# A change to a kernel

A Trainium2 kernel in raw Bass. Each change is traced through the code before it is run; then its result is given, and at the end why.

## The inputs

From the reference program:

~~~python
kernel_name = 'mk_flamingo_gated_d2_seqx_r4_7173f2'
~~~

The reference program's inputs, by name, type and shape:

~~~text
x: float32 [16, 128, 256]
ctx_1024: float32 [16, 128, 256]
mask_Bx1xS2_bk0: bool [16, 1, 128]
g_xattn: float32 [2]
g_ffn: float32 [2]
L0_ffn_Wg: float32 [256, 8]
L0_ffn_W_in: float32 [8, 256, 1024]
L0_ffn_W_out: float32 [8, 512, 256]
L1_xattn_Wq: float32 [256, 256]
L1_xattn_bq: float32 [256]
L1_xattn_Wk: float32 [256, 256]
L1_xattn_bk: float32 [256]
L1_xattn_Wv: float32 [256, 256]
L1_xattn_bv: float32 [256]
L1_ffn_gate_w: float32 [8, 256]
L1_ffn_w1: float32 [8, 256, 1024]
L1_ffn_w2: float32 [8, 1024, 256]
~~~

## The kernel

This version passes the check below. Parts that the changes do not touch are left out, as marked.

~~~python
import math
from contextlib import ExitStack
import numpy as np
import concourse.bass as bass
from concourse import mybir
ALU = mybir.AluOpType
ACT = mybir.ActivationFunctionType
AX = mybir.AxisListType
F32 = mybir.dt.float32
F32R = mybir.dt.float32r
BF16 = mybir.dt.bfloat16
F16 = mybir.dt.float16
# ... lines 13 to 15 left out
P = 128
NB, S, D = 16, 128, 256
T = NB * S
DC = D // P
E, K = 8, 2
QB = 4
NQ = NB // QB
# ... lines 23 to 26 left out
CAP = math.ceil(K * T / E * 1.25)
CT = CAP // P
# ... lines 29 to 33 left out
NA = max(TILES0, 2 * PAIRS1)
# ... lines 35 to 39 left out
PIECES = 4
# ... lines 41 to 58 left out
MAP_BLOCKS = 2
# ... lines 60 to 79 left out
def build(nc, x, ctxt, mask, g_xattn, g_ffn, wg0, w_in, w_out, wq, bq, wk, bk, wvT, wv, bvc, bv, wg1T, w1, w2, cf_d, out):
    with ExitStack() as ctx:
        def sb(name, shape, dt=F32):
            return ctx.enter_context(nc.sbuf_tensor(name, shape, dt))
        def sem(name):
            return ctx.enter_context(nc.semaphore(name))
# ... lines 86 to 94 left out
        vv = sb("vv", [P, NB, D])
        xn = sb("xn", [P, 2, QB, D])
        xT = sb("xT", [P, DC, QN])
        h1 = flat(cT_all[:, :, :])[:, 0:GROUPS * 512]
# ... lines 99 to 103 left out
        hhi, hlo = (sb(n, [P, FB0 * CAP], F32R) for n in ("hhi", "hlo"))
        mask_at = flat(cx[:, 0:QB, :]).bitcast(BF16)
        qT = flat(cx[:, 2 * QB:3 * QB, :]).rearrange("p (c n) -> p c n", c=DC)
# ... lines 107 to 113 stand in the diff
        bqbk = sb("bqbk", [P, DC])
        q_bias = sb("q_bias", [P, DC])
# ... lines 116 to 122 stand in the diff
        tg = sb("tg", [P, 4])
        tg2 = sb("tg2", [P, 1])
        sums = sb("sums", [P, 2, QB])
# ... lines 126 to 163 left out
        def context_at(q):
            return cT_all[:, :, q * QN:(q + 1) * QN]
# ... lines 166 to 173 left out
        PA, PB, PC, PD = psum("PA"), psum("PB"), psum("PC"), psum("PD")
# ... lines 175 to 177 left out
        wvg_psum = PA[:, 0, 0:(DC + 1) * E]
        def c(name):
            return cf[:, CF[name][0]:CF[name][1]]
        ident, decay = c("ident"), c("decay")
        before, ones_b = (cb[:, a:b] for a, b in (CB["before"], CB["ones"]))
# ... lines 183 to 198 left out
        def yk(q, k):
            return ((ys[:, 0:QB, :], ys[:, QB:2 * QB, :]),
                    (xg[:, 2 * CT - QB:2 * CT, :], ring[:, 0:QB * D].rearrange("p (b d) -> p b d", b=QB)))[q % 2][k]
        cf_in, cb_ready, g_in, small_in, mask_in = (sem(n) for n in (
            "cf_in", "cb_ready", "g_in", "small_in", "mask_in"))
        x_in = [sem(f"x_in{q}") for q in range(NQ)]
        ctx_in = [sem(f"ctx_in{q}") for q in range(NQ)]
        zero_ready, zero_out = sem("zero_ready"), sem("zero_out")
        sq_ready, ret_done, ret_used = sem("sq_ready"), sem("ret_done"), sem("ret_used")
        evac_ready, evac_done = sem("evac_ready"), sem("evac_done")
        v_ready = sem("v_ready")
        a_done, row_read = sem("a_done"), sem("row_read")
        wv_in, wg_ready, x1_ready, vg_done, vg_ready = (sem(n) for n in (
            "wv_in", "wg_ready", "x1_ready", "vg_done", "vg_ready"))
        var_ready, sd_ready = sem("var_ready"), sem("sd_ready")
        mean_ready, square_ready = sem("mean_ready"), sem("square_ready")
        ln_ready, root2_ready = sem("ln_ready"), sem("root2_ready")
# ... lines 216 to 227 left out
        win_in, wout_in = [[sem(f"{n}{layer}") for layer in (0, 1)] for n in ("win_in", "wout_in")]
        win_hi, win_lo, wout_hi, wout_lo = [[sem(f"{n}{layer}") for layer in (0, 1)] for n in (
            "win_hi", "win_lo", "wout_hi", "wout_lo")]
        g0_in = [sem(f"g0_in{s}") for s in range(2 * CT)]
        s0_out = [sem(f"s0_out{s}") for s in range(2 * CT)]
        xt0_done, xt0_hi, xt0_lo, hid0_done, gelu_done, hid0_used, h0_hi, h0_lo = (sem(n) for n in (
            "xt0_done", "xt0_hi", "xt0_lo", "hid0_done", "gelu_done", "hid0_used", "h0_hi", "h0_lo"))
        y0_done, y0_evac, ys0_free = sem("y0_done"), sem("y0_evac"), sem("ys0_free")
# ... lines 236 to 252 left out
        EV1 = {at: k + 1 for k, at in enumerate((
            ("cT", 0), ("v", 0), ("xT", 0), ("s", 0), ("w", 0), ("xT", 1), ("xT", 2), ("xT", 3), ("wv", 0),
            ("cT", 1), ("v", 1), ("cT", 2), ("cT", 3), ("v", 2), ("v", 3)))}
# ... lines 256 to 262 stand in the diff
            return context_at(NQ - 1) if q % 2 else xT[:, :, :]
# ... lines 264 to 270 stand in the diff
                if 0 <= q < NQ:
                    EV2[n, q] = len(EV2) + 1
        VAR, COEF, XN = {}, {}, {}
# ... lines 274 to 292 left out
        def piece_in(w, n):
# ... lines 294 to 300 left out
        def y1_at(par, t):
            return (PC, PD)[par][:, t, :]
# ... lines 303 to 308 left out
        def _(sp):
            for q in range(NQ):
                sp.dma_start(xs[:, q * QB:(q + 1) * QB, :],
                             x[q * QB:(q + 1) * QB].rearrange("b p d -> p b d")).then_inc(x_in[q], 16)
                if q == 0:
                    sp.dma_start(cf[:, :], cf_d).then_inc(cf_in, 16)
                sp.dma_start(cx[:, q * QB:(q + 1) * QB, :],
                             ctxt[q * QB:(q + 1) * QB].rearrange("b p d -> p b d")).then_inc(ctx_in[q], 16)
                if q == 0:
# ... lines 318 to 324 stand in the diff
                    for n, w in enumerate((wg0, wg1T)):
                        sp.dma_start(wg[:, n, :, 0:E], w.rearrange("(c p) e -> p c e", p=P)).then_inc(small_in, 16)
            sp.dma_start(wv_rows, wv.rearrange("(c p) d -> p c d", p=P)).then_inc(wv_in, 16)
            sp.dma_start(mask8[:, :], mask.rearrange("b o s -> (b o s)").partition_broadcast(P)).then_inc(mask_in, 16)
            def load(layer, wanted, first):
                src, n = ((w_in_v, w_out_v), (w1_v, w2_v))[layer][1 - first], (DC, (FB0, FB1)[layer])[1 - first]
                dst = raw[:, 0:WIN] if first else raw[:, WIN:WIN + (WOUT0, WOUT1)[layer]]
                sp.dma_start(dst.rearrange("p (c f) -> p c f", c=n), src[wanted])\
                    .then_inc((win_in if first else wout_in)[layer], 16)
            load(0, 0, False)
            sp.wait_ge(zero_ready, 1)
            for n in range(K * NQ):
                sp.dma_start(tiles(y_rows, n * QN, QB), ys[:, 0:QB, :]).then_inc(zero_out, 16)
            for q in range(NQ):
                if q == NQ - 1:
                    sp.wait_ge(ret_done, NQ)
                    load(0, 0, True)
                sp.wait_ge(xn_ready, XN[1, q])
                sp.dma_start(tiles(xn_rows[0], q * QN, QB), xn[:, q % 2]).then_inc(xn_out0[q % 2], 16)
            sp.wait_ge(xt0_done, PAIRS)
            for e in range(1, E):
                for hi, lo, first in ((win_hi[0], win_lo[0], True), (wout_hi[0], wout_lo[0], False)):
                    sp.wait_ge(hi, 2 * e)
                    sp.wait_ge(lo, 2 * e)
                    load(0, e, first)
            def fetch(q):
                for k in range(K):
                    sp.dma_start(yk(q, k), tiles(y_rows, k * T + q * QN, QB)).then_inc(y_in[q], 16)
            for hi, lo, first in ((win_hi[0], win_lo[0], True), (wout_hi[0], wout_lo[0], False)):
                sp.wait_ge(hi, 2 * E)
                sp.wait_ge(lo, 2 * E)
                load(1, 0, first)
            for s in range(2 * CT):
                sp.wait_ge(s0_out[s], 16 * E // 2)
            for q in range(NQ):
                if q >= 2:
                    sp.wait_ge(yk_used, q - 1)
                fetch(q)
            for q in range(NQ):
                sp.wait_ge(pv_used, q + 1)
                sp.dma_start(tiles(out, q * QN, QB), xs[:, q * QB:(q + 1) * QB, :]).then_inc(base_out, 16)
                if q == NQ - 1:
                    sp.wait_ge(gate_rows_ready, 1)
                    sp.dma_start(tiles(xn_rows[1], 0, NB)[:, :, D:DG], gate_rows[:, :, :]).then_inc(gate_out, 16)
                sp.wait_ge(xn_ready, XN[3, q])
                sp.dma_start(tiles(xn_rows[1], q * QN, QB)[:, :, 0:D], xn[:, xn3(q)]).then_inc(xn_out1[xn3(q)], 16)
            sp.wait_ge(tab_ready, 1)
            with sp.Fori(0, PAIRS1) as j:
                changes = sp.value_load(tabi[0:1, TAB_LANDED, bass.ds(j, 1)], min_val=0, max_val=16 * (E + 1))
                with sp.If(changes > 0):
# ... lines 375 to 377 left out
                    for hi, lo, first in ((win_hi[1], win_lo[1], True), (wout_hi[1], wout_lo[1], False)):
                        sp.wait_ge(hi, need)
                        sp.wait_ge(lo, need)
                        load(1, e, first)
        @block.gpsimd
        def _(pool):
            pool.memset(ys[:, 0:QB, :], 0.0).then_inc(zero_ready, 1)
            for t in range(NQ):
# ... lines 386 to 390 left out
                if t == 0:
                    pool.wait_ge(cf_in, 16)
                    pool.wait_ge(small_in, 16 * 9)
                    pool.tensor_tensor(bqbk[:, :], bqk[:, 0, :], bqk[:, 1, :], ALU.mult).then_inc(wide_ready, 1)
                    for k in range(DC):
                        pool.tensor_tensor(bv_wide[:, k, :], c("ones"), bqk[:, 2, k:k + 1].broadcast_to([P, P]),
                                           ALU.mult).then_inc(wide_ready, 1)
            def value_bias(n):
                pool.wait_ge(evac_done, EV1["v", n // QB])
                ins = pool.tensor_tensor(vv[:, n, :], vv[:, n, :], bvb[:, :], ALU.add)
                if n % QB == QB - 1:
                    ins.then_inc(v_ready, 1)
            def gather0(e, behind=None):
                for t in range(CT):
                    s = (e % 2) * CT + t
                    if behind is not None:
                        pool.wait_ge(hid0_done, behind * STEPS0 + t + 2)
                    pool.indirect_dma_start(xg[:, s, :], None, xn_rows[0].ap(), bass.IndirectOffsetOnAxis(
                        ap=row_x[:, e % E * CT + t:e % E * CT + t + 1], axis=0)).then_inc(g0_in[s], 16)
                    if behind in (0, 1) and t < QB:
                        value_bias(behind * QB + t)
            def scatter0(e):
                for t in range(CT):
                    s = (e % 2) * CT + t
                    pool.wait_ge(y0_evac, 2 + e * CT + t + 1)
                    pool.indirect_dma_start(y_rows.ap(), bass.IndirectOffsetOnAxis(
                        ap=row_y[:, e * CT + t:e * CT + t + 1], axis=0), ys[:, s, :], None).then_inc(s0_out[s], 16)
                    if e >= 1:
                        pool.wait_ge(s0_out[s - CT if s >= CT else s + CT], 16 * ((e + 1) // 2))
                        pool.sem_inc(ys0_free, 1)
# ... lines 421 to 432 left out
            def share(q):
                pool.wait_ge(y_in[q], 32)
                n = q * QB + QB - 1
                rows = [yk(q, k)[:, QB - 1, :] for k in range(K)]
                for k in range(K):
                    ins = pool.tensor_tensor(rows[k], rows[k], gates[:, k * NB + n:k * NB + n + 1]
                                             .broadcast_to([P, D]), ALU.mult)
                for k in range(K):
                    ins.then_inc(pool_chain, 1)
                    pool.wait_ge(pool_chain, (q - 1) * K + k + 1)
# ... lines 443 to 449 stand in the diff
            early, last = slice(0, NB - QB), slice(NB - QB, NB)
            pool.wait_ge(chosen_ready, 1)
            pool.tensor_tensor(rr[:, 0, early], top[:, early, 1], top[:, early, 0], ALU.subtract)\
# ... lines 453 to 475 left out
            def gate1(p):
                for j in (2 * p, 2 * p + 1):
# ... lines 478 to 483 left out
                    pool.tensor_tensor(at, at, at_row[:, D:D + 1], ALU.add).then_inc(slot_gate_ready, 1)
# ... lines 485 to 519 left out
        def _(act):
# ... lines 521 to 533 left out
            def normalise(n, q, dst):
                act.wait_ge(coef_ready, COEF[n, q])
                for b in range(QB):
                    ins = act.activation(dst[:, b, :], xs[:, q * QB + b, :], ACT.Identity,
                                         scale=rstd[:, place(n, q), b:b + 1], bias=nmr[:, place(n, q), b:b + 1])
                ins.then_inc(xn_ready if n else xn0_ready, 1)
            def context_out(q):
                act.wait_ge(evac_ready, EV1["cT", q])
                act.activation(context_at(q), turned_at(q)[:, :, :], ACT.Copy).then_inc(evac_done, 1)
            def sums_out():
                act.wait_ge(evac_ready, EV1["s", 0])
                act.activation(flat(wg_mean[:, :, :]), wg_sum, ACT.Copy, scale=-1.0 / D).then_inc(evac_done, 1)
            def weights_out():
                act.wait_ge(evac_ready, EV1["w", 0])
                for k in range(DC):
                    act.activation(wqkT[:, k, :], PD[:, 1 - k, 0:D], ACT.Copy)
                    act.activation(q_bias[:, k:k + 1], q_bias_psum[k], ACT.Copy)
                    act.activation(wg[:, 1, k, E:E + 1], key_bias_psum[k], ACT.Copy, scale=SCALE)
                act.activation(row_term[:, :], row_term_psum, ACT.Copy, scale=SCALE).then_inc(evac_done, 1)
            def values_out(q):
                act.wait_ge(evac_ready, EV1["v", q])
                act.activation(flat(vv[:, q * QB:(q + 1) * QB, :]), flat(values_at(q)[:, :, :]), ACT.Copy)\
                    .then_inc(evac_done, 1)
            def rows_out(q):
                act.wait_ge(evac_ready, EV1["xT", q])
# ... lines 559 to 565 stand in the diff
                normalise(1, q, xn[:, q % 2])
            root(0, 0)
            normalise(0, 0, xn0[0])
            context_out(0)
# ... lines 570 to 592 left out
            def win0(e, k):
                act.wait_ge(win_in[0], e * 16 + 16)
                act.activation(whi[:, k * 2 * F0:(k + 1) * 2 * F0], raw[:, k * 2 * F0:(k + 1) * 2 * F0], ACT.Copy)\
                    .then_inc(win_hi[0], 1)
            def wout0(e, k):
                act.wait_ge(wout_in[0], e * 16 + 16)
                act.activation(whi[:, wout_half(k)], raw[:, wout_half(k)], ACT.Copy).then_inc(wout_hi[0], 1)
# ... lines 600 to 602 left out
            def hid0(e, first=False):
                for s in range(STEPS0 + 1):
# ... lines 605 to 611 left out
                    if s >= 1:
                        act.wait_ge(hid0_used, e * STEPS0 + s + 2)
                        act.activation(hid_at(hhi, s - 1), ga[:, (s - 1) % 4, :], ACT.Copy).then_inc(h0_hi, 1)
                    if s in (2, 4) and not first:
                        wout0(e, s // 2 - 1)
            def evac0(par, e, tiles_now):
                for t in tiles_now:
                    act.wait_ge(y0_done, e * CT + t + 1)
                    act.wait_ge(ys0_free, e * CT + t + 1)
                    act.activation(ys[:, par * CT + t, :], PD[:, (par * CT + t) % 2, 0:D], ACT.Copy)\
                        .then_inc(y0_evac, 1)
# ... lines 623 to 637 left out
            act.sem_inc(y0_evac, 2)
# ... lines 639 to 643 left out
            with act.Fori(0, E // 2 - 1) as i:
                for par in (1, 0):
                    e = i * 2 + 2 - par
# ... lines 647 to 661 stand in the diff
            def queries_out(q):
                act.wait_ge(evac2_ready, EV2["qT", q])
                for k in range(DC):
                    ins = act.activation(qT[:, k, :], PB[:, k, :], ACT.Identity, bias=q_bias[:, k:k + 1])
                ins.then_inc(evac2_done, 1)
            def exponents(q):
                act.wait_ge(sc_ready, q + 1)
                for b in range(QB):
                    ins = act.activation(prb[:, b, :], scores_at(q)[:, b * S:(b + 1) * S], ACT.Exp,
                                         bias=att[:, q % 2, 1, b:b + 1], scale=SCALE,
                                         accum_out=att[:, q % 2, 2, b:b + 1])
                ins.then_inc(exp_done, 1)
            def shares_turned(q):
                act.wait_ge(evac2_ready, EV2["pT", q])
                act.activation(pT[:, :, :], PA[:, 1, :].rearrange("p (b s) -> p b s", b=QB), ACT.Copy)\
                    .then_inc(evac2_done, 1)
            def last_norm(q):
# ... lines 679 to 684 stand in the diff
                rows_turned(t)
                if t >= 1:
                    exponents(t - 1)
# ... lines 688 to 702 left out
            def row_sums(q):
# ... lines 704 to 706 left out
                act.activation(mv[:, m, :, 0], sums[:, n - 1, :], ACT.Copy, scale=-1.0 / D).then_inc(mean_ready, 1)
                act.wait_ge(mean_ready, n)
                for b in range(QB):
                    ins = act.activation(junk[:, b, :], xs[:, q * QB + b, :], ACT.Square,
                                         bias=mv[:, m, b, 0:1], accum_out=mv[:, m, b, 1:2])
                ins.then_inc(square_ready, 1)
# ... lines 713 to 722 left out
            for b in range(QB):
                ins = act.activation(rr[:, 1, early + b:early + b + 1], rr[:, 0, early + b:early + b + 1], ACT.Exp,
# ... lines 725 to 805 left out
        def _(dve):
            links = [0]
            def link(ins):
                links[0] += 1
                ins.then_inc(chain, 1)
                dve.wait_ge(chain, links[0])
            def norm_stats(n, q):
                for b in range(QB):
                    ins = dve.bn_stats(stats[:, b, :], xs[:, q * QB + b, :])
                link(ins)
                for b in range(QB):
                    ins = dve.bn_aggr(mv[:, place(n, q), b, :], stats[:, b, :])
# ... lines 818 to 824 left out
            def best_two(src, tiles):
                for b in tiles:
                    ins = dve.max(top[:, b, :], src[:, b, :])
                link(ins)
                for b in tiles:
                    ins = dve.max_index(topi[:, b, :], top[:, b, :], src[:, b, :])
# ... lines 831 to 879 left out
            link(dve.tensor_copy(cb[:, :], cf[:, CF["before"][0]:CF["ones"][1]]))
# ... lines 881 to 891 left out
            def one_hots(layer):
# ... lines 893 to 898 left out
                dve.sem_inc(cum_ready, 1)
# ... lines 900 to 913 left out
            def turned_slots(layer):
# ... lines 915 to 917 left out
                dve.sem_inc(rows_ready, 1)
            slot, real = (PD[:, 0, 128 + n * NA:128 + (n + 1) * NA] for n in range(MAP_BLOCKS))
            def maps(layer, high_slot):
                dve.tensor_tensor(oha, high_slot.unsqueeze(2).broadcast_to([P, NG, NA]),
                                  c("iota_a").unsqueeze(1).broadcast_to([P, NG, NA]), ALU.is_equal)\
# ... lines 923 to 926 left out
                for n in range(MAP_PARTS):
                    at = slice(n * NG // MAP_PARTS, (n + 1) * NG // MAP_PARTS)
                    dve.tensor_tensor(ohb[:, at, :], smi[:, 1, at].unsqueeze(2).broadcast_to([P, NG // MAP_PARTS, P]),
                                      c("iota").unsqueeze(1).broadcast_to([P, NG // MAP_PARTS, P]), ALU.is_equal)\
                        .then_inc(map_ready, 1)
# ... lines 932 to 938 stand in the diff
            pick()
            link(dve.tensor_scalar(sm[:, 1, :], smi[:, 0, :], float(CAP), float(64), ALU.is_ge, ALU.mult))
            link(dve.scalar_tensor_tensor(sm[:, 2, :], eidx[:, :], float(CT), smi[:, 2, :], ALU.mult, ALU.add))
            link(dve.tensor_tensor(sm[:, 3, :], sm[:, 1, :], sm[:, 2, :], ALU.add))
            dve.wait_ge(zero_out, 16 * K * NQ)
            maps(0, sm[:, 3, :])
            link(dve.tensor_tensor(lg[:, :, :], lg[:, :, :], top[:, :, 0:1].broadcast_to([P, NB, E]), ALU.subtract))
            of_token = root_of(1)
            link(dve.tensor_tensor(lg[:, :, :], lg[:, :, :], of_token.unsqueeze(2).broadcast_to([P, NB, E]), ALU.mult))
            link(dve.tensor_tensor(rr[:, 0, :], top[:, :, 1], top[:, :, 0], ALU.subtract))
            link(dve.tensor_tensor(rr[:, 0, :], rr[:, 0, :], of_token, ALU.mult))
            dve.sem_inc(e_arg, 1)
            value_gates(0)
# ... lines 952 to 957 left out
            dve.sem_inc(target0_ready, 1)
            def gates0():
# ... lines 960 to 964 left out
                for k, p in enumerate((rr[:, 3, :], rr[:, 1, :])):
                    ins = dve.tensor_tensor(sm[:, 5, k * NB:(k + 1) * NB], p, sm[:, 4, k * NB:(k + 1) * NB], ALU.mult)
# ... lines 967 to 971 left out
                for k in range(K):
                    ins = dve.tensor_tensor(gates[:, k * NB:(k + 1) * NB], sm[:, 5, k * NB:(k + 1) * NB],
# ... lines 974 to 1017 left out
            dve.sem_inc(h0_lo, 4)
            dve.sem_inc(ys0_free, 2 * CT)
# ... lines 1020 to 1022 left out
            dve.sem_inc(hid0_used, 2)
# ... lines 1024 to 1036 left out
            def split1(before_it, hi_done, done, piece, now=range(PIECES)):
                for n in now:
                    dve.wait_ge(hi_done, before_it + n + 1)
                    low(piece(wlo, n), piece(raw, n), piece(whi, n)).then_inc(done, 1)
            def combine(q):
                dve.wait_ge(y_in[q], 32)
                for k in range(K):
                    for b in range(QB - 1 if q else QB):
                        n = q * QB + b
                        ins = dve.scalar_tensor_tensor(xs[:, n, :], yk(q, k)[:, b, :],
                                                       gates[:, k * NB + n:k * NB + n + 1], xs[:, n, :],
                                                       ALU.mult, ALU.add)
                    link(ins)
                if q:
# ... lines 1051 to 1062 stand in the diff
                quad = slice(q * QB, (q + 1) * QB)
                link(dve.tensor_tensor(lg[:, quad, :], logits[:, quad, 0:E],
                                       sd[:, place(2, q), :].unsqueeze(2).broadcast_to([P, QB, E]), ALU.mult))
                link(dve.tensor_tensor(part_lg[:, :, :], mixed[:, quad, :],
                                       att[:, q % 2, 3, :].unsqueeze(2).broadcast_to([P, QB, E]), ALU.mult))
                dve.sem_inc(lg_used, 1)
                link(dve.tensor_tensor(lg[:, quad, :], lg[:, quad, :], part_lg[:, :, :], ALU.add))
            def attended(q):
                dve.wait_ge(pv_done, q + 1)
                for b in range(QB):
                    xb = xs[:, q * QB + b, :]
                    n = q - NQ + 2
                    ins = dve.scalar_tensor_tensor(xb, PC[:, b // 2, (b % 2) * D:(b % 2 + 1) * D],
                                                   att[:, q % 2, 3, b:b + 1], xb, ALU.mult, ALU.add,
                                                   accum_out=sums[:, n, b:b + 1] if n >= 0 else None)
                link(ins)
                dve.sem_inc(pv_used, 1)
            def row_terms(q):
# ... lines 1081 to 1083 left out
                dve.sem_inc(row_read, 1)
            def highest(q):
# ... lines 1086 to 1088 left out
                link(dve.scalar_tensor_tensor(of[:, 5, :], of[:, 0, :], SCALE, of[:, 4, :], ALU.mult, ALU.add))
                link(dve.scalar_tensor_tensor(of[:, 1, :], of[:, 5, :], -1.0, of[:, 4, :], ALU.mult, ALU.add))
                dve.sem_inc(sc_ready, 1)
# ... lines 1092 to 1095 left out
            def chosen(q):
                best_two(lg, range(q * QB, (q + 1) * QB))
            def joined(q):
# ... lines 1099 to 1115 stand in the diff
                highest(t)
                if t >= 1:
                    shares(t - 1)
# ... lines 1119 to 1132 left out
            dve.sem_inc(chosen_ready, 1)
# ... lines 1134 to 1254 left out
        def _(pe):
            def turn(src, dst=PB):
                for k in range(DC):
                    for b in range(QB):
                        mm = pe.transpose(dst[:, k, b * P:(b + 1) * P], src[:, b, k * P:(k + 1) * P], ident)
                return mm
            def product(dst, lhs, rhs):
                for k, (a, b) in enumerate(zip(lhs, rhs)):
                    mm = pe.matmul(dst, a, b, start=(k == 0), stop=(k == len(lhs) - 1))
                return mm
            def router(layer, q):
# ... lines 1266 to 1273 left out
                for b in range(QB):
                    mm = product(dst[:, b * wide:(b + 1) * wide], [src[:, k, b * P:(b + 1) * P] for k in range(DC)],
# ... lines 1276 to 1283 left out
            def retention(q):
# ... lines 1285 to 1289 left out
                for n in range(2):
                    mm = pe.matmul(retained_at(q)[:, n, :], decay, flat(cx2[:, q % 2, 2 * n:2 * n + 2, :]), start=True, stop=True)
# ... lines 1292 to 1294 left out
            def weights(k):
# ... lines 1296 to 1300 left out
                else:
                    pe.wait_ge(evac_done, EV1["s", 0])
                product(q_bias_psum[k], [w_k[:, m, at] for m in range(DC)], [bqk[:, 0, m:m + 1] for m in range(DC)])
                product(key_bias_psum[k], [w_q[:, m, at] for m in range(DC)], [bqk[:, 1, m:m + 1] for m in range(DC)])
                mm = product(PD[:, 1 - k, 0:D], [w_q[:, m, at] for m in range(DC)], [w_k[:, m, :] for m in range(DC)])
                if k == DC - 1:
                    mm.then_inc(evac_ready, 1)
            def value_weights():
# ... lines 1309 to 1315 left out
                product(wvg_psum[:, DC * E:(DC + 1) * E], [bv_wide[:, m, :] for m in range(DC)],
                        [wg[:, 1, m, 0:E] for m in range(DC)]).then_inc(evac_ready, 1)
            def context(q):
                pe.wait_ge(ctx_in[q], 16)
                if q >= 1:
                    pe.wait_ge(evac_done, EV1["xT", NQ - 1] if q == 1 else EV1["v", 1])
                turn(cx[:, q * QB:(q + 1) * QB, :], turned_at(q)).then_inc(evac_ready, 1)
            def rows(q):
                pe.wait_ge(x1_ready, q + 1)
                pe.wait_ge(evac_done, EV1["xT", q - 1] if q else EV1["cT", 0])
                turn(xs[:, q * QB:(q + 1) * QB, :]).then_inc(evac_ready, 1)
            def values(q):
                pe.wait_ge(evac_done, EV1["cT", q])
                if q == 0:
                    pe.wait_ge(small_in, 16 * 9)
                cT = context_at(q)
# ... lines 1332 to 1338 stand in the diff
                if q >= 2:
                    pe.wait_ge(ret_used, NQ)
# ... lines 1341 to 1352 stand in the diff
            context(0)
            busy(4)
            values(0)
# ... lines 1356 to 1364 left out
            busy(5, PA)
# ... lines 1366 to 1373 left out
            def ranks(layer):
# ... lines 1375 to 1379 left out
                pe.matmul(PD[:, 1, 0:E * NG], ones_b, flat(cum[:, :, :]), start=False, stop=True).then_inc(rank_done, 1)
            def invert(layer):
                pe.wait_ge(slot_ready, layer + 1)
                for g in range(NG):
                    if g % (NG // MAP_PARTS) == 0:
                        pe.wait_ge(map_ready, layer * MAP_PARTS + g // (NG // MAP_PARTS) + 1)
                    mm = pe.matmul(PD[:, 0, 128:128 + MAP_BLOCKS * NA], ohb[:, g, :], rhs_a[:, g, :], start=(g == 0),
# ... lines 1387 to 1397 left out
            def exact(dst, lhs_hi, lhs_lo, rhs_hi, rhs_lo, first=True, last=True):
                n = len(lhs_hi)
                for k in range(n):
                    for a, b in ((lhs_hi, rhs_hi), (lhs_hi, rhs_lo), (lhs_lo, rhs_hi)):
                        mm = pe.matmul(dst, a[k], b[k], start=(first and k == 0 and a is lhs_hi and b is rhs_hi),
                                       stop=(last and k == n - 1 and a is lhs_lo))
                return mm
            def xt0(i, par, e, pair, filler=0):
                if pair == 2:
                    pe.wait_ge(xt0_lo, e * PAIRS + 1)
                for t in tiles_of(pair):
                    s = par * CT + t
                    pe.wait_ge(g0_in[s], i * 16 + 16)
                    for k in range(DC):
                        mm = pe.transpose(bank0(pair)[:, t - tiles_of(pair)[0], k, :], xg[:, s, k * P:(k + 1) * P], ident)
# ... lines 1413 to 1415 left out
            def hid0(i, par, e, width, steps_now):
                for s in steps_now:
# ... lines 1418 to 1422 left out
                    for n in range(2):
                        col = n * F0 + fb * P
                        for k in range(DC):
                            if s == 0 and n == 0:
                                pe.wait_ge(win_lo[0], e * DC + k + 1)
                            mm = exact((PA, PC)[s % 2][:, n, 0:width],
# ... lines 1429 to 1432 left out
            def out0(par, e, width, tiles_now):
                for t in tiles_now:
# ... lines 1435 to 1437 left out
                    pe.wait_ge(y0_evac, e * CT + t + 1)
# ... lines 1439 to 1446 left out
            def expert0(i, par, e):
# ... lines 1448 to 1463 left out
                output(range(1, CT))
# ... lines 1465 to 1467 left out
            with pe.Fori(0, E // 2) as i:
                for par in range(2):
                    expert0(i, par, i * 2 + par)
# ... lines 1471 to 1486 stand in the diff
            def queries(t):
                pe.wait_ge(evac2_done, EV2["xT2", t])
                for m in range(DC):
                    mm = product(PB[:, m, :], [wqkT[:, k, m * P:(m + 1) * P] for k in range(DC)],
                                 [xT[:, k, :] for k in range(DC)])
                mm.then_inc(evac2_ready, 1)
            def shares_turned(q):
                pe.wait_ge(exp_done, q + 1)
                if q >= 1:
                    pe.wait_ge(evac2_done, EV2["pT", q - 1])
                for b in range(QB):
                    mm = pe.transpose(PA[:, 1, b * S:(b + 1) * S], prb[:, b, :], ident)
# ... lines 1499 to 1506 stand in the diff
                pe.matmul(scores_at(t), ident16[:, :], mask_at[:, t * QN:(t + 1) * QN], start=True, stop=False)
                pe.wait_ge(evac2_done, EV2["qT", t])
                for b in range(QB):
                    for k in range(DC):
                        mm = pe.matmul(scores_at(t)[:, b * S:(b + 1) * S], qT[:, k, b * P:(b + 1) * P],
                                       cT[:, k, b * P:(b + 1) * P], start=False,
                                       stop=(b == QB - 1 and k == DC - 1))
                mm.then_inc(sc_done, 1)
            def mixed(q):
# ... lines 1516 to 1518 left out
                for b in range(QB):
                    n = NB * (E + 1) + (q * QB + b) * E
                    mm = pe.matmul(PD[:, 0, n:n + E], pT[:, b, :], vg[:, q * QB + b, :], start=True, stop=True)
                mm.then_inc(lg_done, 1)
            def attended(q):
                if q >= 1:
                    pe.wait_ge(pv_used, q)
                else:
                    pe.wait_ge(v_ready, NQ)
                for b in range(QB):
                    mm = pe.matmul(PC[:, b // 2, (b % 2) * D:(b % 2 + 1) * D], pT[:, b, :], vv[:, q * QB + b, :],
                                   start=True, stop=True)
                mm.then_inc(pv_done, 1)
            for t in range(NQ):
                rows_turned(t)
# ... lines 1534 to 1552 left out
            def xt1(i, par, p, filler=0):
                pe.wait_ge(xt1_lo, p + 1)
                for t in range(2):
# ... lines 1556 to 1559 left out
                    for k in range(DC):
                        mm = pe.transpose(PB[:, par, k * WIDE1 + t * P:k * WIDE1 + (t + 1) * P],
                                          xg1[s][:, k * P:(k + 1) * P], ident)
                mm.then_inc(xt1_done, 1)
            def hid1(par, p, g):
# ... lines 1565 to 1568 left out
                for n in range(2):
                    f = 2 * g + n
                    mm = exact(PA[:, g % 2, n * WIDE1:(n + 1) * WIDE1],
# ... lines 1572 to 1574 left out
            def out1(par, p, g):
# ... lines 1576 to 1579 left out
                for t in range(2):
                    for n in range(2):
# ... lines 1582 to 1585 left out
                        mm = pe.matmul(y1_at(par, t)[:, 0:D], hlo[:, a:a + P], whi[:, at], start=False,
# ... lines 1587 to 1615 left out
def flat(ap):
    return ap.rearrange("p a b -> p (a b)")
# ... lines 1618 to 1645 left out
~~~

## The check

Each version is built for the chip and then run in the instruction-level simulator with its race detector on. The run must end, and the outputs must be finite and agree with the reference within bounds. A version can fail by a data race, a semaphore race, a deadlock, NaN or inf, wrong values, a read of memory that it has not written, or a refusal by the build. The simulator fills memory that was never written with NaN and refuses most reads of bytes that still belong to an earlier tile.

## Change 1, to the kernel above

~~~diff
--- before.py
+++ after.py
@@ -107,7 +107,8 @@
         xg = sb("xg", [P, 2 * CT, D])
         ys = sb("ys", [P, 2 * CT, D])
         mask8 = sb("mask8", [P, NB * S], U8)
-        wqkv = sb("wqkv", [P, 3, DC, D])
+        wqkv = sb("wqkv", [P, 2, DC, D])
+        wvx = sb("wvx", [P, DC, D + E])
         bqk = sb("bqk", [P, 3, DC])
         bvb = sb("bvb", [P, D])
         wg = sb("wg", [P, 2, DC, E + 1])
@@ -116,7 +117,7 @@
         row_term = sb("row_term", [P, 1])
         ident16 = sb("ident16", [P, P], BF16)
         wg_mean = sb("wg_mean", [P, 2, E])
-        wvg = sb("wvg", [P, DC + 1, E])
+        vg_bias = sb("vg_bias", [P, E])
         vg = sb("vg", [P, NB, E])
         part_lg = sb("part_lg", [P, QB, E])
         gts = sb("gts", [P, 4])
@@ -256,7 +257,9 @@
         def retained_at(q):
             return PC if q == NQ - 1 else PA
         def values_at(q):
-            return PB if q == 2 else PC
+            return PC
+        def value_banks(q):
+            return (PA, PB) if q % 2 else (PC, PD)
         def turned_at(q):
             return PA if q == NQ - 1 else PB
         def rows_at(q):
@@ -264,7 +267,7 @@
         def logits_at(q):
             return (PD, PC)[q // 2][:, q % 2, 0:QB * E]
         def vg_at(q):
-            return (PA, PD)[q // 2][:, q % 2, 0:QB * E]
+            return PA[:, q % 2, 0:QB * E]
         EV2 = {}
         for t in range(NQ + 1):
             for n, q in (("xT2", t), ("qT", t), ("pT", t - 1)):
@@ -318,7 +321,8 @@
                     sp.dma_start(gts[:, 0:2], g_xattn.partition_broadcast(P)).then_inc(g_in, 16)
                     sp.dma_start(gts[:, 2:4], g_ffn.partition_broadcast(P)).then_inc(g_in, 16)
                     for n, w in enumerate((wq, wk, wvT)):
-                        sp.dma_start(wqkv[:, n, :, :], w.rearrange("(c p) d -> p c d", p=P)).then_inc(small_in, 16)
+                        sp.dma_start(wqkv[:, n, :, :] if n < 2 else wvx[:, :, 0:D],
+                         w.rearrange("(c p) d -> p c d", p=P)).then_inc(small_in, 16)
                     for n, b in enumerate((bq, bk, bvc)):
                         sp.dma_start(bqk[:, n, :], b).then_inc(small_in, 16)
                     sp.dma_start(bvb[:, :], bv.partition_broadcast(P)).then_inc(small_in, 16)
@@ -443,7 +447,10 @@
                     ins = pool.tensor_tensor(xs[:, n, :], xs[:, n, :], rows[k], ALU.add)
                 ins.then_inc(share_done, 1)
             pool.wait_ge(gates_ready, 1)
-            for q in range(1, NQ):
+            share(1)
+            for n in range(3 * QB, 4 * QB):
+                value_bias(n)
+            for q in range(2, NQ):
                 share(q)
             pool.drain()
             gate_step = (NQ - 1) * K + 1
@@ -559,7 +566,8 @@
                 act.activation(rows_at(q), PB[:, :, :], ACT.Copy).then_inc(evac_done, 1)
             def value_weights_out():
                 act.wait_ge(evac_ready, EV1["wv", 0])
-                act.activation(flat(wvg[:, :, :]), wvg_psum, ACT.Copy).then_inc(evac_done, 1)
+                act.activation(wvx[:, :, D:D + E], wvg_psum[:, 0:DC * E].rearrange("p (c e) -> p c e", e=E), ACT.Copy)
+                act.activation(vg_bias[:, :], wvg_psum[:, DC * E:(DC + 1) * E], ACT.Copy).then_inc(evac_done, 1)
             def normalise1(q):
                 if q >= 2:
                     act.wait_ge(xn_out0[q % 2], 16 * (q // 2))
@@ -647,15 +655,17 @@
                     hid0(e)
                     out0(par, e)
             hid0(E - 1)
-            evac0(1, E - 1, range(CT))
-            context_out(2)
-            context_out(3)
-            act.preload_act_table_set("natural_log_exp_and_others")
             def split1(arrived, count, done, piece, now=range(PIECES)):
                 act.wait_ge(arrived, count)
                 for n in now:
                     act.activation(piece(whi, n), piece(raw, n), ACT.Copy).then_inc(done, 1)
-            split1(win_in[1], 16, win_hi[1], piece_in)
+            for t in range(CT):
+                evac0(1, E - 1, [t])
+                if t < PIECES:
+                    split1(win_in[1], 16, win_hi[1], piece_in, (t,))
+            context_out(2)
+            context_out(3)
+            act.preload_act_table_set("natural_log_exp_and_others")
             def rows_turned(q):
                 act.wait_ge(evac2_ready, EV2["xT2", q])
                 act.activation(xT[:, :, :], PB[:, :, :], ACT.Copy).then_inc(evac2_done, 1)
@@ -679,6 +689,12 @@
                 if q >= 2:
                     act.wait_ge(xn_out1[xn3(q)], 16)
                 normalise(3, q, xn[:, xn3(q)])
+            def wide_values_out(q):
+                act.wait_ge(evac_ready, EV1["v", q])
+                for n in range(2):
+                    ins = act.activation(vv[:, q * QB + 2 * n:q * QB + 2 * n + 2, :], value_banks(q)[n][:, :, 0:D], ACT.Copy)
+                ins.then_inc(evac_done, 1)
+            wide_values_out(3)
             root(2, 0)
             normalise(2, 0, xn[:, 0])
             for t in range(NQ - 1):
@@ -932,7 +948,14 @@
             def value_gates(q):
                 dve.wait_ge(vg_done, q + 1)
                 link(dve.tensor_tensor(vg[:, q * QB:(q + 1) * QB, :], vg_at(q).rearrange("p (b e) -> p b e", e=E),
-                                       wvg[:, DC:DC + 1, :].broadcast_to([P, QB, E]), ALU.add))
+                                       vg_bias[:, :].unsqueeze(1).broadcast_to([P, QB, E]), ALU.add))
+                dve.sem_inc(vg_ready, 1)
+            def wide_gates(q):
+                dve.wait_ge(evac_ready, EV1["v", q])
+                for n in range(2):
+                    ins = dve.tensor_tensor(vg[:, q * QB + 2 * n:q * QB + 2 * n + 2, :], value_banks(q)[n][:, :, D:D + E],
+                                            vg_bias[:, :].unsqueeze(1).broadcast_to([P, 2, E]), ALU.add)
+                link(ins)
                 dve.sem_inc(vg_ready, 1)
             one_hots(0)
             dve.wait_ge(rank_done, 1)
@@ -1051,12 +1074,12 @@
                     dve.wait_ge(share_done, q)
             masks()
             split1(0, win_hi[1], win_lo[1], piece_in)
-            value_gates(2)
+            wide_gates(2)
             def values_joined(q):
-                dve.wait_ge(evac_ready, EV1["v", q])
-                dve.tensor_tensor(vv[:, q * QB:(q + 1) * QB, :],
-                                  flat(values_at(q)[:, :, :]).rearrange("p (b d) -> p b d", b=QB),
-                                  bvb[:, :].unsqueeze(1).broadcast_to([P, QB, D]), ALU.add).then_inc(v_ready, 1)
+                for n in range(2):
+                    ins = dve.tensor_tensor(vv[:, q * QB + 2 * n:q * QB + 2 * n + 2, :], value_banks(q)[n][:, :, 0:D],
+                                            bvb[:, :].unsqueeze(1).broadcast_to([P, 2, D]), ALU.add)
+                ins.then_inc(v_ready, 1)
             def mixed_logits(q):
                 dve.wait_ge(lg_done, NQ + q + 1)
                 dve.wait_ge(root2_ready, q + 1)
@@ -1099,17 +1122,15 @@
                 combine(q)
                 dve.sem_inc(yk_used, 1)
                 norm_stats(2, q)
+            values_joined(2)
             joined(0)
-            value_gates(3)
-            values_joined(2)
+            wide_gates(3)
             coefs(2, 0)
             for t in range(NQ - 1):
                 joined(t + 1)
                 if t >= 2:
                     attended(t - 2)
                 coefs(2, t + 1)
-                if t == 0:
-                    values_joined(3)
                 row_terms(t)
                 if t >= 2:
                     norm_stats(3, t - 2)
@@ -1332,7 +1353,14 @@
                 for b in range(QB):
                     mm = product(values_at(q)[:, b // 2, (b % 2) * D:(b % 2 + 1) * D],
                                  [cT[:, k, b * P:(b + 1) * P] for k in range(DC)],
-                                 [wqkv[:, 2, k, :] for k in range(DC)])
+                                 [wvx[:, k, 0:D] for k in range(DC)])
+                mm.then_inc(evac_ready, 1)
+            def wide_values(q):
+                pe.wait_ge(evac_done, EV1["cT", q])
+                cT = context_at(q)
+                for b in range(QB):
+                    mm = product(value_banks(q)[b // 2][:, b % 2, 0:D + E],
+                                 [cT[:, k, b * P:(b + 1) * P] for k in range(DC)], [wvx[:, k, :] for k in range(DC)])
                 mm.then_inc(evac_ready, 1)
             def rows_router(q):
                 pe.wait_ge(evac_done, max(EV1["xT", q], EV1["w", 0]))
@@ -1341,12 +1369,10 @@
                 router(0, q)
             def value_gates(q, tiles_now=range(QB)):
                 pe.wait_ge(evac_done, max(EV1["cT", q], EV1["wv", 0]))
-                if q >= 2:
-                    pe.wait_ge(y0_evac, 2 + E * CT)
                 cT = context_at(q)
                 for b in tiles_now:
                     mm = product(vg_at(q)[:, b * E:(b + 1) * E], [cT[:, k, b * P:(b + 1) * P] for k in range(DC)],
-                                 [wvg[:, k, :] for k in range(DC)])
+                                 [wvx[:, k, D:D + E] for k in range(DC)])
                 if QB - 1 in tiles_now:
                     mm.then_inc(vg_done, 1)
             retention(0)
@@ -1471,16 +1497,18 @@
             pe.wait_ge(hid0_used, E * STEPS0 + 2)
             context(2)
             context(3)
-            value_gates(2)
-            value_gates(3)
-            values(2)
-            values(3)
-            for n in range(16):
-                pe.matmul(PA[:, 0, 0:P], ident, decay, start=True, stop=True)
+            pe.wait_ge(y0_evac, 2 + E * CT)
+            wide_values(2)
+            wide_values(3)
+            pe.wait_ge(v_ready, 3)
+            pe.wait_ge(vg_ready, 3)
+            for n in range(32):
+                pe.matmul(PC[:, 0, 0:P], ident, decay, start=True, stop=True)
             def rows_turned(t):
                 pe.wait_ge(xn_ready, XN[2, t])
                 if t == 0:
-                    pe.wait_ge(v_ready, NQ - 1)
+                    pe.wait_ge(evac_done, EV1["v", 3])
+                    pe.wait_ge(vg_ready, NQ)
                 else:
                     pe.wait_ge(evac2_done, EV2["qT", t - 1])
                 turn(xn[:, 0]).then_inc(evac2_ready, 1)
@@ -1499,8 +1527,6 @@
                 mm.then_inc(evac2_ready, 1)
             def scores(t):
                 pe.wait_ge(pad_ready, 2)
-                if t == 1:
-                    pe.wait_ge(vg_ready, NQ)
                 if t >= 2:
                     pe.wait_ge(exp_done, t - 1)
                 cT = context_at(t)
~~~

### Trace

1. Inventory in diff order.
- `wqkv` shrinks to two matrices; new `wvx` is [P, DC, D+E].
- `wvg` is replaced by `vg_bias` [P, E].
- `values_at` is always PC. `value_banks` gives (PC, PD) for q=2 and (PA, PB) for q=3.
- `vg_at` is always PA.
- SP loads `wvT` into `wvx[:, :, 0:D]`, on `small_in`.
- Pool runs `share(1)`, then `value_bias(12..15)` on `evac_done` and `v_ready`, then `share(2)` and `share(3)`.
- ACT `value_weights_out` writes `wvx[:, :, D:D+E]` and `vg_bias`.
- ACT interleaves `evac0(1, E-1, [t])` with `split1` pieces, before `context_out(2)` and `context_out(3)`.
- ACT adds `wide_values_out(3)`, on `evac_ready` and `evac_done`.
- DVE adds `wide_gates`, rewrites `values_joined` without a wait, and drops `values_joined(3)`.
- PE `values` reads `wvx`; `wide_values` is added; the waits around the filler and in `rows_turned(0)` change; the `vg_ready` wait in `scores(1)` is removed.

2. Storage. The old `wqkv` takes 3·2·256·4 = 6144 bytes per partition. The new pair takes 4096 + 2·264·4 = 6208. `wvg` took 96 bytes and `vg_bias` takes 32. The total is unchanged. The `small_in` count stays at 3 + 3 + 1 + 2 = 9, which agrees with the waits for `16 * 9`.

3. Are all `wvx` bytes written before `wide_values` reads them? Columns 0:256 come from the SP load, and `values(0)` waits for `small_in` on the same PE queue earlier. Columns 256:264 come from `value_weights_out`, whose last activation raises `evac_done` to 9. `wide_values(2)` waits for `EV1["cT", 2]` = 12. ACT is strict FIFO, and its first copy precedes the one carrying the increment; the later `evac_done` increments come from the same engine. The read is covered. The write of columns D:D+E does not overlap the 0:D read in `values`.

4. Shapes. A `wide_values` product writes `value_banks(q)[b // 2][:, b % 2, 0:264]`, which is 1056 bytes. That fits a 2 KiB bank, and each b has its own bank. For q=2: PC bank 0, PC bank 1, PD bank 0, PD bank 1. The DVE operands are one PSUM tensor and one SBUF tensor of [P, 2, 8] or [P, 2, 256], which is legal for VectorE. Pool touches only `vv` and `bvb`, both in SBUF.

5. Do the wide products overwrite live PSUM? CAP = ceil(2·2048/8·1.25) = 640, so CT = 5. PE waits for `y0_evac` 2 + 40 = 42, so every expert output tile in PD has been copied out. `hid0_used` at its final value precedes that, so the last hidden tiles in PA and PC have been consumed. `context(3)` turns into PA and `context(2)` into PB. `wide_values(3)` waits for `evac_done` 13, which follows both copies. These writes are ordered.

6. ACT interleaving. For t = 0..3, `evac0(1, 7, [t])` waits for `y0_done`, then piece t of `whi` is written. Could PE still be reading the first-layer input weights in `whi`? Matmuls complete in program order and the last hidden products precede the first `y0_done` of expert 7, so those reads are finished. `win_in[1]` reaches 16 after SP sees `win_hi[0]` and `win_lo[0]` at 2E; those splits concern expert 7's input weights and precede its hidden products. No cycle shows here.

7. The `evac_done` count. From the printed dictionary: cT0=1, v0=2, xT0=3, s=4, w=5, xT1=6, xT2=7, xT3=8, wv=9, cT1=10, v1=11, cT2=12, cT3=13, v2=14, v3=15. The same numbers index `evac_ready` (PE) and `evac_done` (evacuator). PE side: `context(2)` makes `evac_ready` 12, `context(3)` 13, `wide_values(2)` 14, `wide_values(3)` 15. Thus `wide_values_out(3)` passes `act.wait_ge(evac_ready, EV1["v", q])` at 15.

8. Evacuator side. After v1 the count is 11. `context_out(2)` makes 12 and `context_out(3)` makes 13. Who supplies number 14, for v2? It is evacuated on DVE: `wide_gates(2)` ends in `dve.sem_inc(vg_ready, 1)`, and `values_joined(2)` ends in `ins.then_inc(v_ready, 1)`. Neither touches `evac_done`. `wide_values_out(3)` adds one through `ins.then_inc(evac_done, 1)`, so the count becomes 14 and not 15.

9. Who needs 15? PE in `rows_turned(0)`: `pe.wait_ge(evac_done, EV1["v", 3])`. Pool in `value_bias(12)`: `pool.wait_ge(evac_done, EV1["v", n // QB])` with n // QB = 3. Before the change no printed line waited on `evac_done` above 13, so the two DVE evacuations could leave it at 13 harmlessly. Could a left-out line supply one more? An extra increment before cT3 would let the numbered waits such as `EV1["cT", q]` pass one evacuation early. The printed lines between `context_out(3)` and `wide_values_out(3)` contain none. Left-out later lines cannot be excluded by reading them, but nothing printed supplies it.

10. Consequence. PE stops before turning `xn[:, 0]`. It never increments `evac2_ready` for `("xT2", 0)`, so ACT stops in `rows_turned(0)`. Pool stops after `share(1)`, so `share(2)` never runs. DVE then stops before `combine(2)`, in `coefs(2, 1)`, for want of ACT's `root(2, 1)`. SP waits for `pv_used`, which needs PE's `attended`. No printed release exists, so all engines wait.

11. Is another fault met sooner? The filler's `v_ready >= 3` is fed by Pool for v0 and v1, by DVE for v2, and now by Pool for v3. The v3 increment is not ordered after DVE's v2, so the wait for 3 could be met by the wrong one. Pool, however, never gets past its wait for 15, so that increment does not occur in the run. The count of 3 is reached by v0, v1, v2.

12. ACT's `wide_values_out(3)` reads PA and PB columns 0:D, and DVE's `wide_gates(3)` reads columns D:D+E of the same banks. Both are released by `evac_ready` 15 and nothing printed orders them with each other. The Trainium skill's PSUM page says even two reads by ScalarE and VectorE on one bank and quadrant collide if simultaneous. DVE reaches its read only after both halves of `combine(0)` and the surrounding work, while ACT can read directly after the preload. Overlap is therefore possible, not certain.

13. The filler writes PC bank 0 after `v_ready` 3 and `vg_ready` 3. In this run these cover DVE's reads of v2 and its gates, so the overwrite is ordered.

14. Weighing. The missing `evac_done` increment stops PE and Pool on every schedule. The read/read bank collision depends on timing, and the semaphore ambiguity lies behind the blocked Pool wait. The forecast is a hang: `evac_done` ends at 14 against waits for 15.

Verdict before the run: it deadlocks (chance of passing: 4 in 100).

### Result

The version failed with a data race.

~~~text
PsumBankConflict: PSUM bank conflict (core 0): DVE READ(PA) and the earlier Activation READ(PA) both use PSUM bank 0, partitions 0-31, and nothing orders them: the earlier instruction is Activation instruction #301 and engine DVE is only synchronized with Activation instructions through #300.
Prior Instruction I-1958 : ACT Activation wait:S[evac_ready]>=15 out=[dt.float32@vv_set+3072:[[4096, 128], [1, 512]]] in=[dt.float32@PA_set:[[1024, 128], [512, 2], [1, 256]], 0, 1, 0] func=ActivationFunctionType.Copy 
Current Instruction I-3395 : DVE TensorTensor wait:S[evac_ready]>=15 out=[dt.float32@vg_set+96:[[128, 128], [1, 16]]] in=[dt.float32@PA_set+256:[[1024, 128], [512, 2], [1, 8]], dt.float32@vg_bias_set:[[8, 128], [0, 2], [1, 8]]] op=AluOpType.add 
Prior Instruction Traceback:
  File 
~~~

## Trying a fix

Step 12 found it: Activation #301 (I-1958) and DVE I-3395 read PA bank 0 after `evac_ready` 15, with DVE synchronized only through #300. DVE must wait for ACT's copies, so `evac_done` must reach 15 (step 8) and Pool's v3 increment must follow v2 (step 11).

~~~diff
--- before.py
+++ after.py
@@ -449,4 +449,5 @@
             pool.wait_ge(gates_ready, 1)
             share(1)
+            pool.wait_ge(v_ready, 3)
             for n in range(3 * QB, 4 * QB):
                 value_bias(n)
@@ -693,6 +694,6 @@
                 act.wait_ge(evac_ready, EV1["v", q])
                 for n in range(2):
-                    ins = act.activation(vv[:, q * QB + 2 * n:q * QB + 2 * n + 2, :], value_banks(q)[n][:, :, 0:D], ACT.Copy)
-                ins.then_inc(evac_done, 1)
+                    act.activation(vv[:, q * QB + 2 * n:q * QB + 2 * n + 2, :], value_banks(q)[n][:, :, 0:D], ACT.Copy)\
+                        .then_inc(evac_done, 1)
             wide_values_out(3)
             root(2, 0)
@@ -1125,4 +1126,5 @@
             values_joined(2)
             joined(0)
+            dve.wait_ge(evac_done, EV1["v", 3])
             wide_gates(3)
             coefs(2, 0)
~~~

Both ACT copies now count, so `evac_done` goes from 13 to 15 only after PA and PB are read, and DVE reads afterwards. The increments follow PE's wait for 13. Pool's wait for three on `v_ready` keeps v3 out of PE's count; DVE supplies v2 before `joined(0)`, needing nothing later from Pool. No printed cycle appears. The remaining risk is a left-out `evac_done` increment or a fault the first stop hid. Chance of passing: 84 in 100.

The patched version passed the check.

The pass confirms the order between the two reads and shows that every printed wait for `evac_done` 15 is met; the patched version was not run on a chip. The patch cures the fault. The "must" of the try is too strict: the rule asks for an order between the two reads in either direction, and Pool's v3 increment is safe after PE's wait as well as after the v2 increment. DVE's gates for q=3 now wait for both ACT copies, and Pool's last bias additions wait for DVE's v2. The counting hunk and Pool's wait were not tested alone, so neither is proven separately.

## Why change 1 failed

The deciding rule is in the message and in the Trainium skill's PSUM page: ScalarE and VectorE accesses to one bank and quadrant must be ordered, even two reads of different columns. A shared wait on the producer does not order them. Before the change, DVE alone evacuated the last values and their gates, through `values_joined(3)` and `value_gates(3)`.

A chip would be exposed too. The PSUM page reports `PSUM_COLLISION` and mostly wrong data for such reads that overlap in time. Whether these two would overlap on a chip was not run.

The trace in hindsight. Step 12 found the pair and its missing order, then dismissed it: "Overlap is therefore possible, not certain." It assumed that the check needs coincidence in time. The race detector needs only the absence of an order.

Step 14 repeated this with "depends on timing", and ranked the hang first without asking whether both reads execute before it. They do by the printed order. ACT issues `wide_values_out(3)` before `root(2, 0)`, and DVE issues `wide_gates(3)` right after `joined(0)`. Neither depends on the stalled waits, and a hang shows only once every engine has stopped.

The count in steps 8 and 9, 14 against waits for 15, stands on the printed lines, but the hang was not run. The patched version ran to the end with those waits kept and one more increment.

Step 11 used the blocked Pool wait to set aside the mixed `v_ready` count. Once 15 is reached, that shelter is gone: Pool's v3 increment would be ordered neither after PE's wait nor after DVE's v2 increment that PE counts. Whether the check would have objected was not run, since the patch orders it.

To carry over. When a change lets two engines access one PSUM bank and quadrant, even by reads of different columns, look for a chain of waits that leads from one access to the other, directly or through another engine. A shared wait on the producer is no such chain. An unordered pair that executes before a stall is reported before the hang.
